# A change to a kernel

A Trainium2 kernel in Tile. Each change is traced through the code before it is run; then its result is given, and at the end why.

## The inputs

The reference program's inputs, by name, type and shape:

~~~text
x: float32 [8, 512, 256]
ctx_768: float32 [8, 64, 192]
mask_BxS2_bk0: bool [8, 64]
mask_BxS_bf1: bool [8, 512]
mask_BxS2_bf1: bool [8, 64]
L0_xattn_W_q: float32 [256, 512]
L0_xattn_W_k: float32 [192, 512]
L0_xattn_W_v: float32 [192, 512]
L0_xattn_W_o: float32 [512, 256]
L0_xattn_b_o: float32 [256]
L0_ffn_expert_sel: float32 [16, 256]
L0_ffn_keys: float32 [16, 256, 64]
L0_ffn_values: float32 [16, 64, 256]
L0_ffn_route_scale: float32 [1]
L1_xattn_Wq: float32 [256, 128]
L1_xattn_Wk: float32 [192, 128]
L1_xattn_Wv: float32 [192, 256]
L1_xattn_W_film_in: float32 [256, 512]
L1_xattn_b_film_in: float32 [512]
L1_xattn_W_film_out: float32 [256, 512]
L1_xattn_b_film_out: float32 [512]
L1_xattn_g_norm_in: float32 [256]
L1_xattn_b_norm_in: float32 [256]
L1_xattn_g_norm_out: float32 [256]
L1_xattn_b_norm_out: float32 [256]
L1_xattn_g_ffn: float32 [256]
L1_xattn_b_ffn: float32 [256]
L1_xattn_W1: float32 [256, 1024]
L1_xattn_b1: float32 [1024]
L1_xattn_W2: float32 [1024, 256]
L1_xattn_b2: float32 [256]
L1_xattn_log_dt: float32 [256]
L1_xattn_A_re: float32 [256, 64]
L1_xattn_A_im: float32 [256, 64]
L1_xattn_C_re: float32 [256, 64]
L1_xattn_C_im: float32 [256, 64]
L1_xattn_D_skip: float32 [256]
L1_xattn_mod_gate: float32 []
L1_ffn_gate_w: float32 [8, 256]
L1_ffn_ln_gamma: float32 [256]
L1_ffn_ln_beta: float32 [256]
L1_ffn_fc1s: float32 [8, 1024, 256]
L1_ffn_b1s: float32 [8, 1024]
L1_ffn_fc2s: float32 [8, 256, 1024]
L1_ffn_b2s: float32 [8, 256]
~~~

## The kernel

This version passes the check below. Parts that the changes do not touch are left out, as marked.

~~~python
import math
from types import SimpleNamespace
from contextlib import ExitStack
import concourse.bass as bass
import concourse.tile as tile
from concourse import mybir
from concourse._compat import with_exitstack
from concourse.masks import make_identity
F32 = mybir.dt.float32
I32 = mybir.dt.int32
U8 = mybir.dt.uint8
F16 = mybir.dt.float16
BF16 = mybir.dt.bfloat16
AF = mybir.ActivationFunctionType
ALU = mybir.AluOpType
AX = mybir.AxisListType
PSUM = bass.MemoryType.PSUM
DRAM = bass.MemoryType.DRAM
P = 128
B, S, D = 8, 512, 256
NT = B * S
TPB = S // P
NTILE = NT // P
SC, DC = 64, 192
H0, H1 = 8, 4
NE0, NE1 = 16, 8
FF = 1024
NF = FF // P
NSTATE = 64
KTOP0 = 4
KTOP1 = 32
CAP = NT // NE1
NQ = CAP // P
ROW = D + NE1
EPS = 1e-5
FMAX = 3.4028234663852886e38
PAD = -1e30
LISTED = 8192
TOK_SHIFT = 2048.0
IN_TIME = (0, 1, 3, 2)
SEARCH_ROUNDS = 13
BUILD_STEPS = 175
ROUND = 12582912.0
INV2PI = 1.0 / (2.0 * math.pi)
PI_A = 6.28125
PI_B = 2.0 * math.pi - PI_A
SIN_MAX = 3.1415925
LN2_A = 0.693359375
LN2_B = math.log(2.0) - LN2_A
@with_exitstack
def xattn_ffn_two_layers(ctx: ExitStack, tc: tile.TileContext, a: dict, out: bass.AP):
    nc = tc.nc
    def pool(stack, name, bufs=1, **kw):
        return stack.enter_context(tc.tile_pool(name=name, bufs=bufs, **kw))
    const = pool(ctx, "const")
    pt = [pool(ctx, "pt%d" % i, 1, space=PSUM) for i in range(2)]
    pm = [pool(ctx, "pm%d" % i, 2, space=PSUM) for i in range(2)]
    po = pool(ctx, "po", 2, space=PSUM)
    small = pool(ctx, "small", 4)
    dram = pool(ctx, "dram", 1, space=DRAM)
    turn = [0]
    def ps_t(i):
        return pt[i].tile([P, 512], F32, name="ps_t")
    def ps_m(i=None):
        if i is None:
            turn[0] += 1
            i = turn[0] % 2
        return pm[i].tile([P, 512], F32, name="ps_m")
    def ps_o():
        return po.tile([P, 512], F32, name="ps_o")
    def load(p, name, src, shape, dtype=F32, eng=None):
        t = p.tile(shape, dtype, name=name)
        (eng or nc.sync).dma_start(t, src)
        return t
    def spread_row(p, name, src, eng=None):
        return load(p, name, src.partition_broadcast(P), [P, src.shape[0]], F32, eng)
    def bcast(ap, shape):
        return ap.to_broadcast(shape)
    def of_half(h):
        return slice(0, TPB) if h is None else slice(h, TPB, 2)
    def js_of(h):
        return range(TPB)[of_half(h)]
    def tiles(b, h=None):
        s = of_half(h)
        return slice(b * TPB + s.start, b * TPB + s.stop, s.step)
    xr = a["x"].rearrange("(t p) d -> p t d", p=P)
    outr = out.rearrange("(t p) d -> p t d", p=P)
    mid_x = dram.tile([NT, D], F32, name="mid_x")
    midr = mid_x.rearrange("(t p) d -> p t d", p=P)
    tab = dram.tile([NT, ROW], F32, name="tab")
    tabr = tab.rearrange("(t p) d -> p t d", p=P)
    ident = const.tile([P, P], F32, name="ident")
    make_identity(nc, ident)
    ident_h = const.tile([P, P], BF16, name="ident_h")
    nc.vector.tensor_copy(ident_h, ident)
    mhalf = const.tile([P, 1], F32, name="mhalf")
    nc.gpsimd.memset(mhalf, -0.5)
    Kf = const.tile([P, 12, D], F32, name="Kf")
    scores = const.tile([P, NTILE, NE1], F32, name="scores")
    def key_bias(p, src, name):
        m8 = p.tile([P, B * SC], U8, name=name + "_u8")
        nc.scalar.dma_start(m8, src.partition_broadcast(P))
        mb = p.tile([P, B * SC], F32, name=name)
        nc.vector.tensor_scalar(mb, m8, 1.0, FMAX, ALU.subtract, ALU.mult)
        return mb
    def inv_sqrt(dst, var):
        nc.gpsimd.tensor_scalar(dst, var, EPS, None, ALU.add)
        nc.gpsimd.tensor_tensor(dst, dst, bcast(mhalf, dst.shape), ALU.pow)
    class Norm:
        def __init__(self, name, twice=False, scale_only=False):
            self.mv = const.tile([P, NTILE, 2], F32, name="mv_" + name)
            self.rs = const.tile([P, NTILE], F32, name="rs_" + name)
            self.nm = None if scale_only else const.tile([P, NTILE], F32, name="nm_" + name)
            self.r2 = const.tile([P, NTILE], F32, name="r2_" + name) if twice else None
        def rows(self, src, t):
            st = small.tile([P, 6], F32, name="bnst")
            nc.vector.bn_stats(st, src)
            nc.vector.bn_aggr(self.mv[:, t, :], st)
        def close(self, b, h=None, shift=True):
            sl = tiles(b, h)
            inv_sqrt(self.rs[:, sl], self.mv[:, sl, 1])
            if self.nm is not None and shift:
                nc.vector.scalar_tensor_tensor(
                    self.nm[:, sl], self.mv[:, sl, 0], -1.0, self.rs[:, sl], ALU.mult, ALU.mult
                )
            if self.r2 is not None:
                r2 = self.r2[:, sl]
                nc.gpsimd.tensor_tensor(r2, self.rs[:, sl], self.rs[:, sl], ALU.mult)
                nc.gpsimd.tensor_tensor(r2, r2, self.mv[:, sl, 1], ALU.mult)
                inv_sqrt(r2, r2)
        def apply(self, dst, src, t):
            nc.scalar.activation(
                dst, src, AF.Identity, bias=self.nm[:, t : t + 1], scale=self.rs[:, t : t + 1]
            )
    n_a0, n_f0 = Norm("a0", scale_only=True), Norm("f0", scale_only=True)
    n_f1, n_out = Norm("f1"), Norm("out")
    n_a1, n_z = Norm("a1", True), Norm("z", True)
    def transposed(i, dst, rows, evict=None):
        n = len(rows) * P
        for k in range(D // P):
            ps = ps_t((i + k) % 2 if i > 1 else i)
            for j, r in enumerate(rows):
                nc.tensor.transpose(ps[:, j * P : (j + 1) * P], r[:, k * P : (k + 1) * P], ident)
            if evict is None:
                nc.scalar.copy(dst[:, k, :], ps[:, :n])
            else:
                evict(dst[:, k, :], ps[:, :n], k)
    def mm(ps, pairs):
        n = len(pairs)
        for i, (lhsT, rhs) in enumerate(pairs):
            nc.tensor.matmul(ps, lhsT, rhs, start=(i == 0), stop=(i == n - 1))
    center = [const.tile([P, P], F32, name="center%d" % i) for i in range(2)]
    nc.vector.tensor_scalar(center[0], ident, 1.0 / D, None, ALU.subtract)
    nc.gpsimd.memset(center[1], -1.0 / D)
    def centered(w, n):
        for c in range(0, n, 512):
            cols = slice(c, min(c + 512, n))
            pss = []
            for m in range(2):
                ps = ps_m()[:, : cols.stop - c]
                mm(ps, [(center[(k + m) % 2], w[:, k, cols]) for k in range(2)])
                pss.append(ps)
            for m in range(2):
                nc.vector.tensor_copy(w[:, m, cols], pss[m])
    def emit(parts):
        due = []
        for i, (g, n, t0, t1) in enumerate(parts):
            due += [(t0 + (t1 - t0) * (k + 0.5) / n, i) for k in range(n)]
        for _, i in sorted(due):
            next(parts[i][0], None)
        for p in parts:
            assert next(p[0], "done") == "done", p
    def two_layers(first, rhs, n=TPB):
        acc = [ps_o() for _ in range(n // 2)]
        for f in range(NF):
            h = first(f)
            yield
            for j in range(n):
                nc.tensor.matmul(
                    acc[j // 2][:, (j % 2) * D : (j % 2 + 1) * D],
                    h[:, j * P : (j + 1) * P],
                    rhs[:, f, :],
                    start=(f == 0 and j % 2 == 0),
                    stop=(f == NF - 1 and j % 2 == 1),
                )
            yield
        return [v.rearrange("p (i d) -> p i d", i=2) for v in acc]
    eb = pool(ctx, "early_b")
    kblk = eb.tile([P, B, H1, SC], F32, name="kblk")
    nc.gpsimd.memset(kblk, 0.0)
    V1T = eb.tile([P, 2, B * SC], F32, name="V1T")
    sr, sl = ExitStack(), ExitStack()
    fw = pool(sr, "f0_c", side="right")
    xa = pool(sr, "xa", 3, side="right")
    f0t = pool(sr, "f0_t", 2, side="right")
    xs = {}
    xt = pool(sl, "xt", 2)
    xts = {}
    xTr = a["xT"].rearrange("(k p) t -> p k t", p=P)
    def load_x(b):
        xs[b] = xa.tile([P, TPB, D], F32, name="xa")
        nc.sync.dma_start(xs[b], xr[:, tiles(b), :])
    def load_xT(b):
        xts[b] = xt.tile([P, 2, S], F32, name="xT")
        nc.sync.dma_start(xts[b], xTr[:, :, b * S : (b + 1) * S])
    cw = pool(sl, "a0_c")
    M0 = cw.tile([P, 2, B, H0, SC], F32, name="M0")
    VO = cw.tile([P, B, H0 // 2, D], F32, name="VO")
    with ExitStack() as s0:
# ... lines 210 to 227 left out
        kT = wp.tile([P, 4, B * SC], F32, name="kT")
        vT = wp.tile([P, 4, B * SC], F32, name="vT")
        sq = wp.tile([P, 4], F32, name="sq")
# ... lines 231 to 236 left out
        for w, dst in ((wk, kT), (wv, vT)):
            for m in range(4):
                ps = ps_m()
                mm(ps, [(w[:, c, m * P : (m + 1) * P], ctxT[:, c, :]) for c in range(2)])
                nc.scalar.copy(dst[:, m, :], ps)
        for h in range(H0):
            r0 = 64 * (h % 2)
# ... lines 244 to 260 left out
        for h in range(H1):
            r = slice(32 * h, 32 * h + 32)
            nc.scalar.copy(kblk[r, :, h, :], ps[r].rearrange("p (b j) -> p b j", b=B))
        for m in range(2):
            ps = ps_m()
            mm(ps, [(wv1[:, c, m * P : (m + 1) * P], ctxT[:, c, :]) for c in range(2)])
            nc.scalar.copy(V1T[:, m, :], ps)
    centered(keys, FF)
    centered(selT, NE0)
    spread = fw.tile([3 * NE0, NF, P], BF16, name="spread")
    with ExitStack() as st:
        sp_i = pool(st, "f0_i").tile([3 * NE0, FF], I32, name="sp_i")
# ... lines 273 to 275 left out
    def conv_kernel(stack):
        kg = pool(stack, "kg")
        shp = [P, D]
        dskip = kg.tile([1, D], F32, name="dskip")
        Kt = kg.tile([P, TPB, D], F32, name="Kt")
        jv = kg.tile([P, 32], F32, name="jv")
        hv = kg.tile([P, 16], F32, name="hv")
        ph = kg.tile([P, 1], F32, name="ph")
        av = kg.tile(shp, F32, name="av")
        bv = kg.tile(shp, F32, name="bv")
        uc = kg.tile(shp, F32, name="uc")
        us = kg.tile(shp, F32, name="us")
        U = kg.tile([P, D // 2, 16], F32, name="U")
        kts = []
        def tt(o, i0, i1, op, eng=nc.vector):
            tc.keep_in_program_order(eng.tensor_tensor(o, i0, i1, op))
        def ts(o, i0, s1, s2, op0, op1=ALU.bypass, eng=nc.vector):
            tc.keep_in_program_order(eng.tensor_scalar(o, i0, s1, s2, op0, op1))
        def reduced(k, w):
            ts(k, w, INV2PI, ROUND, ALU.mult, ALU.add)
            yield
            ts(k, k, ROUND, None, ALU.subtract)
            yield
            nc.vector.scalar_tensor_tensor(w, k, -PI_A, w, ALU.mult, ALU.add)
            yield
            nc.vector.scalar_tensor_tensor(w, k, -PI_B, w, ALU.mult, ALU.add)
            yield
            ts(w, w, SIN_MAX, -SIN_MAX, ALU.min, ALU.max)
        def params():
            nc.sync.dma_start(dskip, a["D_skip"].rearrange("(o d) -> o d", o=1))
            nc.gpsimd.iota(jv, [[1, 32]], base=0, channel_multiplier=0, allow_small_or_imprecise_dtypes=True)
            nc.gpsimd.iota(hv, [[32, 16]], base=0, channel_multiplier=0, allow_small_or_imprecise_dtypes=True)
            nc.gpsimd.memset(ph[0:64], math.pi / 2)
            nc.gpsimd.memset(ph[64:128], 0.0)
            with ExitStack() as sp:
                yield from params_in(pool(sp, "kp"))
            kts.append(pool(stack, "kt"))
        def params_in(kp):
# ... lines 314 to 318 left out
            k, r, p, dt, den, t2 = (kp.tile(shp, F32, name="kp_%d" % i) for i in range(6))
            ki = kp.tile(shp, I32, name="kp_i")
# ... lines 321 to 331 left out
            ts(ki, k, 127.0, 8388608.0, ALU.add, ALU.mult)
            tt(dt, p, ki.bitcast(F32), ALU.mult)
            tt(av, dt, are, ALU.mult)
            tt(bv, dt, aim, ALU.mult)
            yield
            em1, wb, wh = k, r, p
# ... lines 338 to 349 left out
            nc.scalar.activation(wh, wh, AF.Sin)
            q, er, ei = dt, wh, wb
            tt(q, wh, wh, ALU.mult)
            yield
# ... lines 354 to 358 left out
            nc.vector.scalar_tensor_tensor(ei, em1, 1.0, wb, ALU.add, ALU.mult)
            nr, ni, t1 = dt, ldt, k
            tt(nr, cre, er, ALU.mult)
            tt(t1, cim, ei, ALU.mult)
# ... lines 363 to 388 left out
        def u_part(c):
# ... lines 390 to 393 left out
            def per_d(v):
                return bcast(v[:, dsl].unsqueeze(2), shape)
            hb = bcast(hv.unsqueeze(1), shape)
            e = kts[0].tile(shape, F32, name="k_e")
            w = kts[0].tile(shape, F32, name="k_w")
            cs = kts[0].tile(shape, F32, name="k_c")
# ... lines 400 to 404 left out
            yield from reduced(kts[0].tile(shape, F32, name="k_k"), w)
# ... lines 406 to 420 left out
        def v_part(c):
# ... lines 422 to 425 left out
            def per_d(v):
                return bcast(v[:, dsl].unsqueeze(2), shape)
            jb = bcast(jv.unsqueeze(1), shape)
            e = kts[0].tile(shape, F32, name="k_e")
            w = kts[0].tile(shape, F32, name="k_w")
# ... lines 431 to 437 left out
            yield from reduced(kts[0].tile(shape, F32, name="k_k"), w)
# ... lines 439 to 449 left out
        def transform():
            FW = []
            for j, name in enumerate(("k_e", "k_w", "k_c", "k_k")):
                FW.append(kts[0].tile([P, 1024], F32, name=name))
                nc.sync.dma_start(FW[-1], a["FW"].rearrange("(j p) k -> p j k", p=P)[:, j, :])
            tt(Kt[0:1, 0, :], Kt[0:1, 0, :], dskip, ALU.add)
            for f in range(8):
                ps = ps_m()
                mm(ps[:, :D], [(FW[j][:, f * P : (f + 1) * P], Kt[:, j, :]) for j in range(TPB)])
                nc.scalar.copy(Kf[:, f, :], ps[:, :D])
                yield
            nc.vector.tensor_copy(Kf[:, 8:12, :], Kf[:, 0:4, :])
# ... lines 462 to 471 left out
    def attend0(b):
        xb, xT = xs[b], xts.pop(b)
        for j in range(TPB):
            n_a0.rows(xb[:, j, :], b * TPB + j)
            nc.gpsimd.tensor_tensor(xb[:, j, :], xb[:, j, :], bo, ALU.add)
        n_a0.close(b)
        yield
        def weights(j):
# ... lines 480 to 487 left out
            sc = a0t.tile([P, H0, SC], F32, name="sc", bufs=4)
# ... lines 489 to 496 left out
            mx = small.tile([P, H0], F32, name="mx0")
            nc.vector.tensor_reduce(mx, sc, AX.X, ALU.max)
            nc.vector.tensor_tensor(sc, sc, bcast(mx.unsqueeze(2), [P, H0, SC]), ALU.subtract)
            nc.scalar.activation(sc, sc, AF.Exp)
            sm = small.tile([P, H0], F32, name="sm0")
            nc.vector.tensor_reduce(sm, sc, AX.X, ALU.add)
            nc.vector.reciprocal(sm, sm)
            nc.gpsimd.tensor_tensor(sc, sc, bcast(sm.unsqueeze(2), [P, H0, SC]), ALU.mult)
            return sc
        def values(j, sc):
            pe = ps_t(0)
            scf = sc.rearrange("p h j -> p (h j)")
            for q in range(4):
                nc.tensor.transpose(pe[:, q * P : (q + 1) * P], scf[:, q * P : (q + 1) * P], ident)
            eT = a0t.tile([P, 4, P], F32, name="eT")
            nc.scalar.copy(eT.rearrange("p q t -> p (q t)"), pe)
            ps = ps_m(0)
            mm(ps[:, :D], [(eT[:, q, :], VO[:, b, q, :]) for q in range(4)])
            nc.vector.tensor_tensor(xb[:, j, :], ps[:, :D], xb[:, j, :], ALU.add)
            n_f0.rows(xb[:, j, :], b * TPB + j)
        scs = {}
        for j in range(TPB + 2):
            if j < TPB:
                scs[j] = weights(j)
                yield
            if j > 1:
                values(j - 2, scs.pop(j - 2))
                yield
        n_f0.close(b)
    routed = {}
    def route0(b):
        xb = xs[b]
        xT = f0t.tile([P, 2, S], F32, name="xT0")
        transposed(1, xT, [xb[:, j, :] for j in range(TPB)])
        yield
        psr = ps_m(1)
        for j in range(TPB):
            mm(
                psr[:, j * NE0 : (j + 1) * NE0],
                [(xT[:, k, j * P : (j + 1) * P], selT[:, k, :]) for k in range(2)],
            )
        NP = NE0 + 8 - KTOP0
        lg = f0t.tile([P, TPB, NP], F32, name="lg")
        nc.gpsimd.memset(lg[:, :, NE0:NP], PAD)
        rs = n_f0.rs[:, tiles(b)]
        nc.vector.tensor_tensor(
            lg[:, :, 0:NE0],
            psr[:, : TPB * NE0].rearrange("p (j e) -> p j e", j=TPB),
            bcast(rs.unsqueeze(2), [P, TPB, NE0]),
            ALU.mult,
        )
        w = f0t.tile([P, TPB, NE0], F32, name="w")
        nc.scalar.activation(w, lg[:, :, 0:NE0], AF.Exp, scale=-1.0)
        nc.vector.tensor_scalar(w, w, 1.0, None, ALU.add)
        nc.vector.reciprocal(w, w)
        m8 = f0t.tile([P, TPB, 8], F32, name="m8")
        wrk = f0t.tile([P, TPB, NP], F32, name="wrk")
        for j in range(TPB):
            nc.vector.max(m8[:, j, :], lg[:, j, :])
        nc.vector.memset(m8[:, :, KTOP0:8], PAD)
        for j in range(TPB):
            nc.vector.match_replace(wrk[:, j, :], m8[:, j, :], lg[:, j, :], 2.0 * PAD)
        sel = f0t.tile([P, TPB, NE0], F32, name="sel")
        nc.vector.tensor_tensor(sel, wrk[:, :, 0:NE0], lg[:, :, 0:NE0], ALU.not_equal)
        nc.vector.tensor_tensor(w, w, sel, ALU.mult)
        sm = small.tile([P, TPB], F32, name="sm1")
        nc.vector.tensor_reduce(sm, w, AX.X, ALU.add)
        nc.vector.tensor_scalar(sm, sm, 1e-9, None, ALU.max)
        nc.vector.reciprocal(sm, sm)
        nc.vector.scalar_tensor_tensor(sm, sm, rsc, rs, ALU.mult, ALU.mult)
        nc.vector.tensor_tensor(w, w, bcast(sm.unsqueeze(2), [P, TPB, NE0]), ALU.mult)
        w3 = f0t.tile([P, TPB, 3, NE0], BF16, name="w3")
        for i in range(3):
            nc.vector.tensor_copy(w3[:, :, i, :], w)
            if i < 2:
                nc.vector.tensor_tensor(w, w, w3[:, :, i, :], ALU.subtract)
        yield
        pw = pt[1].tile([P, 1024], BF16, name="ps_t")
        for j in range(TPB):
            nc.tensor.transpose(
                pw[: 3 * NE0, j * P : (j + 1) * P], w3[:, j].rearrange("p i e -> p (i e)"), ident_h
            )
        wT = f0t.tile([3 * NE0, S], BF16, name="wT")
        nc.scalar.copy(wT, pw[: 3 * NE0, :S])
        routed[b] = xT, wT
    def experts0(b):
        xb = xs[b]
        xT, wT = routed.pop(b)
        def first(f):
            ps = ps_m(1)
            mm(ps, [(keys[:, k, f * P : (f + 1) * P], xT[:, k, :]) for k in range(2)])
            wB = ps_m(1)
            mm(wB, [(spread[:, f, :], wT)])
            h = f0t.tile([P, S], F32, name="hT", bufs=3)
            nc.scalar.activation(h, ps, AF.Relu)
            nc.vector.tensor_tensor(h, h, wB, ALU.mult)
            return h
        for i, acc in enumerate((yield from two_layers(first, vals))):
            pair = xb[:, 2 * i : 2 * i + 2, :]
            nc.vector.tensor_tensor(pair, acc, pair, ALU.add)
            for j in (2 * i, 2 * i + 1):
                n_a1.rows(xb[:, j, :], b * TPB + j)
        n_a1.close(b)
        nc.sync.dma_start(midr[:, tiles(b), :], xb)
    build = conv_kernel(sl)
    def staged(b):
        load_x(b)
        yield
    def staged_T(b):
        load_xT(b)
        yield
    ns = SimpleNamespace()
    s2l, s2r = ExitStack(), ExitStack()
    def convolving():
        sl.close()
        ns.xb_p = pool(ctx, "xb", 4)
        ns.xi_p = pool(ctx, "xi", 4)
        a1c = ns.a1c = pool(s2l, "a1_c")
        ns.wq1 = load(a1c, "wq1", a["Wq1"].rearrange("(k p) n -> p k n", p=P), [P, 2, P])
        centered(ns.wq1, P)
        nc.vector.tensor_scalar(ns.wq1, ns.wq1, 1.0 / math.sqrt(32.0), None, ALU.mult)
        gate = ns.gate = spread_row(a1c, "gate", a["mod_gate"])
        ns.mb1 = key_bias(a1c, a["mask2"], "mb1")
        tm8 = load(a1c, "tm8", a["tmask"], [P, NTILE], U8)
        ns.tm = a1c.tile([P, NTILE], F32, name="tm")
        nc.vector.tensor_scalar(ns.tm, tm8, 1.0 / H1, None, ALU.mult)
        with ExitStack() as st:
            tmp = pool(st, "a1_w")
            gb = [spread_row(tmp, n, a[n]) for n in ("g_in", "b_in")]
            ns.films = {
                "in": film_weights(tmp, "W_fi", "b_fi", "Fin", gb),
                "out": film_weights(tmp, "W_fo", "b_fo", "Fout"),
            }
        ns.FX = load(a1c, "FX", a["FX"].rearrange("(j p) k -> p j k", p=P), [P, 2, 1024])
        ns.a1t = pool(s2l, "a1_t", 2)
        ns.cvt = pool(s2l, "cv_t", 2)
    def dense():
        sr.close()
        late = pool(s2r, "late", side="right")
        ns.IW = load(late, "IW", a["IW"].rearrange("(f p) t -> p f t", p=P), [P, 8, 2 * P])
        ns.w1 = load(late, "w1", a["W1"].rearrange("(k p) n -> p k n", p=P), [P, 2, FF])
        ns.w2 = load(late, "w2", a["W2"].rearrange("(c p) n -> p c n", p=P), [P, NF, D])
        ns.gff = load(late, "gff", a["g_ffn"], [P, 2])
        ns.bff = load(late, "bff", a["b_ffn"], [P, 2])
        ns.b1 = load(late, "b1", a["b1"], [P, NF])
        ns.b2 = spread_row(late, "b2", a["b2"])
        ns.gout = spread_row(late, "gout", a["g_out"])
        ns.bout = spread_row(late, "bout", a["b_out"])
        ns.gwT = load(late, "gwT", a["gwT"].rearrange("(k p) n -> p k n", p=P), [P, 2, NE1])
        centered(ns.gwT, NE1)
        ns.f1t = pool(s2r, "f1_t", 2, side="right")
        ns.zt_p = pool(s2r, "z_t", side="right")
    def film_weights(tmp, wname, bname, name, gb=None):
        w = load(ns.a1c, name + "_w", a[wname].rearrange("(k p) n -> p k n", p=P), [P, 2, 2 * D])
        brow = ns.a1c.tile([65, 2 * D], F32, name=name + "_b")
        nc.sync.dma_start(brow[64:65, :], a[bname].rearrange("(o d) -> o d", o=1))
        nc.vector.tensor_scalar(brow[64:65, :], brow[64:65, :], ns.gate[64:65, :], None, ALU.mult)
        nc.vector.tensor_scalar(brow[64:65, :D], brow[64:65, :D], 1.0, None, ALU.add)
        nc.vector.tensor_scalar(w, w, ns.gate, None, ALU.mult)
        if gb is not None:
            for rows, v in ((slice(0, P), w), (slice(64, 65), brow[64:65].unsqueeze(1))):
                n = rows.stop - rows.start
                s, h = v[:, :, :D], v[:, :, D:]
                g, b_ = (bcast(t[rows].unsqueeze(1), [n, v.shape[1], D]) for t in gb)
                t = tmp.tile([P, 2, D], F32, name=name + "_t")[rows, : v.shape[1]]
                nc.vector.tensor_tensor(t, s, b_, ALU.mult)
                nc.vector.tensor_tensor(h, h, t, ALU.add)
                nc.vector.tensor_tensor(s, s, g, ALU.mult)
        return w, brow
    def film(which, b):
        w, brow = ns.films[which]
        ps = ps_m(0)
        mm(ps[0:SC, :], [(V1T[:, k, b * SC : (b + 1) * SC], w[:, k, :]) for k in range(2)])
        F = ns.a1t.tile([65, 2 * D], F32, name="F" + which, bufs=1)
        nc.scalar.copy(F[0:SC, :], ps[0:SC, :])
        nc.gpsimd.tensor_copy(F[64:65, :], brow[64:65, :])
        return F
    xbs, xis, ams = {}, {}, {}
    def attend1(b):
        xb = xbs[b] = ns.xb_p.tile([P, TPB, D], F32, name="xb")
        nc.sync.dma_start(xb, midr[:, tiles(b), :])
        xi = xis[b] = ns.xi_p.tile([P, TPB, D], F32, name="xi")
        uT = ns.a1t.tile([P, 2, S], F32, name="uT", bufs=1)
        transposed(0, uT, [xb[:, j, :] for j in range(TPB)])
        psq = ps_m(0)
        mm(psq, [(ns.wq1[:, k, :], uT[:, k, :]) for k in range(2)])
        qT = ns.a1t.tile([P, S], F32, name="qT", bufs=1)
        nc.scalar.copy(qT, psq)
        yield
        am = ns.a1t.tile([P, TPB, SC], F32, name="am", bufs=1)
        scs = []
        for j in range(TPB):
            ps = ps_m(0)
            mm(
                ps[:, : H1 * SC],
                [(qT[:, j * P : (j + 1) * P], kblk[:, b].rearrange("p h j -> p (h j)"))],
            )
            sc = ns.a1t.tile([P, H1, SC], F32, name="sc1", bufs=5)
            nc.vector.scalar_tensor_tensor(
                sc,
                ps[:, : H1 * SC].rearrange("p (h j) -> p h j", h=H1),
                n_a1.rs[:, b * TPB + j : b * TPB + j + 1],
                bcast(ns.mb1[:, b * SC : (b + 1) * SC].unsqueeze(1), [P, H1, SC]),
                ALU.mult,
                ALU.add,
            )
            scs.append(sc)
        yield
        ex = ns.a1t.tile([P, TPB, H1, SC], F32, name="ex", bufs=1)
        chosen = {}
        def weights(j):
            e = ex[:, j]
            nc.gpsimd.tensor_tensor(e, e, chosen.pop(j), ALU.mult)
            sm = small.tile([P, H1], F32, name="sm2")
            nc.vector.tensor_reduce(sm, e, AX.X, ALU.add)
            nc.vector.reciprocal(sm, sm)
            t = b * TPB + j
            nc.vector.tensor_scalar(sm, sm, ns.tm[:, t : t + 1], None, ALU.mult)
            nc.vector.tensor_scalar(am[:, j, :], e[:, 0, :], sm[:, 0:1], None, ALU.mult)
            for h in range(1, H1):
                nc.vector.scalar_tensor_tensor(
                    am[:, j, :], e[:, h, :], sm[:, h : h + 1], am[:, j, :], ALU.mult, ALU.add
                )
        for j in range(TPB):
            sc = scs[j]
            wrk = ns.a1t.tile([P, H1, SC], F32, name="wrk1", bufs=2)
            for i in range(0, KTOP1, 8):
                top = small.tile([P, H1, 8], F32, name="top")
                for h in range(H1):
                    m8 = top[:, h, :]
                    src = sc if i == 0 else wrk
                    nc.vector.max(m8, src[:, h, :])
                    nc.vector.match_replace(wrk[:, h, :], m8, src[:, h, :], -FMAX)
                if i == 0:
                    nc.gpsimd.tensor_tensor(
                        ex[:, j], sc, bcast(top[:, :, 0:1], [P, H1, SC]), ALU.subtract
                    )
                    if j == TPB - 1:
                        nc.scalar.activation(ex, ex, AF.Exp)
                elif j == TPB - 1:
                    weights(i // 8 - 1)
                yield
            chosen[j] = ns.a1t.tile([P, H1, SC], BF16, name="in1", bufs=5)
            nc.vector.tensor_tensor(chosen[j], wrk, sc, ALU.not_equal)
        weights(TPB - 1)
        yield
        Fin = film("in", b)
        pa = ps_t(0)
        for j in range(TPB):
            nc.tensor.transpose(pa[0:SC, j * P : (j + 1) * P], am[:, j, :], ident)
        amT = ams[b] = ns.a1t.tile([65, S], F32, name="amT")
        nc.scalar.copy(amT[0:SC, :], pa[0:SC, :])
        nc.gpsimd.memset(amT[64:65, :], 1.0)
        for j in range(TPB):
            t = b * TPB + j
            ps = ps_m(0)
            mm(ps, [(amT[:, j * P : (j + 1) * P], Fin)])
            v = xi[:, j, :]
            n_a1.apply(v, xb[:, j, :], t)
            nc.vector.scalar_tensor_tensor(v, v, n_a1.r2[:, t : t + 1], ps[:, :D], ALU.mult, ALU.mult)
            nc.vector.tensor_tensor(v, v, ps[:, D:], ALU.add)
    Kf8 = Kf[:, 0:8, :].rearrange("p (c f) d -> p f c d", c=2)
    KfX = Kf[:, 4:12, :].rearrange("p (c f) d -> p f c d", c=2)
    def convolve(b):
        xb, xi, amT = xbs[b], xis[b], ams.pop(b)
        Fout = film("out", b)
        fold = [ns.cvt.tile([P, 2, D], F32, name="fold%d" % i, bufs=1) for i in range(2)]
        nc.vector.tensor_tensor(fold[0], xi[:, 0:2, :], xi[:, 2:4, :], ALU.add)
        nc.gpsimd.tensor_tensor(fold[1], xi[:, 0:2, :], xi[:, 2:4, :], ALU.subtract)
        yield
        yf = [None] * 8
        for f in range(4):
            ps = ps_m(0)
            for c in range(2):
                mm(
                    ps[:, c * D : (c + 1) * D],
                    [
                        (ns.FX[:, h, (4 * c + f) * P : (4 * c + f + 1) * P], fold[(c + f // 2) % 2][:, h, :])
                        for h in range(2)
                    ],
                )
            xf = ps.rearrange("p (c d) -> p c d", c=2)
            for o, (kk, op) in enumerate(((Kf8, ALU.subtract), (KfX, ALU.add))):
                t = ns.cvt.tile([P, 2, D], F32, name="t%d" % o)
                nc.vector.tensor_tensor(t, xf, kk[:, f], ALU.mult)
                y = ns.cvt.tile([P, D], F32, name="yf", bufs=10)
                nc.gpsimd.tensor_tensor(y, t[:, 0, :], t[:, 1, :], op)
                yf[4 * o + f] = y
            yield
        for h in range(2):
            ps = ps_m(0)
            for i, part in enumerate(((0, 1, 6, 7), (4, 5, 2, 3))):
                mm(ps[:, i * D : (i + 1) * D], [(ns.IW[:, f, h * P : (h + 1) * P], yf[f]) for f in part])
            yield
            even = ns.cvt.tile([P, D], F32, name="even")
            nc.scalar.copy(even, ps[:, :D])
            for j, op in ((h, ALU.add), (h + 2, ALU.subtract)):
                t = b * TPB + j
                yv = ns.cvt.tile([P, D], F32, name="yv")
                nc.vector.tensor_tensor(yv, even, ps[:, D:], op)
                u = ns.cvt.tile([P, D], F32, name="u")
                n_a1.apply(u, xb[:, j, :], t)
                psf = ps_m(0)
                mm(psf, [(amT[:, j * P : (j + 1) * P], Fout)])
                nc.vector.tensor_tensor(yv, yv, psf[:, :D], ALU.mult)
                nc.vector.tensor_tensor(yv, yv, psf[:, D:], ALU.add)
                nc.gpsimd.tensor_tensor(xi[:, j, :], yv, u, ALU.add)
                n_f1.rows(xi[:, j, :], t)
                yield
            if b == B - 1:
                n_f1.close(b, h)
        if b < B - 1:
            n_f1.close(b)
    def dense1(b, h=None):
        xb, xi, js = xbs[b], xis[b], js_of(h)
        n = len(js)
        hn = ns.f1t.tile([P, TPB, D], F32, name="hn", bufs=1)
        for i, j in enumerate(js):
            n_f1.apply(hn[:, i, :], xi[:, j, :], b * TPB + j)
            nc.gpsimd.tensor_tensor(xi[:, j, :], xi[:, j, :], ns.b2, ALU.add)
        def affine(dst, src, k):
            nc.scalar.activation(dst, src, AF.Identity, bias=ns.bff[:, k : k + 1], scale=ns.gff[:, k : k + 1])
        hT = ns.f1t.tile([P, 2, S], F32, name="hT1")[:, :, : n * P]
        transposed(1, hT, [hn[:, i, :] for i in range(n)], affine)
        yield
        for j in js:
            nc.gpsimd.tensor_tensor(xb[:, j, :], xb[:, j, :], ns.bout, ALU.add)
        def first(f):
            ps = ps_m(1)[:, : n * P]
            mm(ps, [(ns.w1[:, k, f * P : (f + 1) * P], hT[:, k, :]) for k in range(2)])
            g = ns.f1t.tile([P, S], F32, name="gT", bufs=4)[:, : n * P]
            nc.scalar.activation(g, ps, AF.Gelu, bias=ns.b1[:, f : f + 1])
            return g
        for i, acc in enumerate((yield from two_layers(first, ns.w2, n))):
            pair = js[2 * i : 2 * i + 2]
            rows = xi[:, pair[0] : pair[-1] + 1 : pair.step, :]
            nc.vector.tensor_tensor(rows, acc, rows, ALU.add)
            for j in pair:
                n_out.rows(xi[:, j, :], b * TPB + j)
        n_out.close(b, h, shift=h is None)
    zs = {}
    def settle(b, h=None):
        xb, xi, js = xbs[b], xis[b], js_of(h)
        if b not in zs:
            zs[b] = ns.zt_p.tile([P, TPB, D], F32, name="z")
        for j in js:
            t = b * TPB + j
            r = ns.zt_p.tile([P, D], F32, name="r_out", bufs=2)
            if h is None:
                n_out.apply(r, xi[:, j, :], t)
                nc.gpsimd.tensor_tensor(r, r, ns.gout, ALU.mult)
                nc.vector.tensor_tensor(xb[:, j, :], xb[:, j, :], r, ALU.add)
            else:
                nc.vector.scalar_tensor_tensor(
                    r, xi[:, j, :], n_out.mv[:, t, 0:1], ns.gout, ALU.subtract, ALU.mult
                )
                nc.vector.scalar_tensor_tensor(
                    xb[:, j, :], r, n_out.rs[:, t : t + 1], xb[:, j, :], ALU.mult, ALU.add
                )
            n_z.rows(xb[:, j, :], t)
            yield
        n_z.close(b, h)
        for j in js:
            n_z.apply(zs[b][:, j, :], xb[:, j, :], b * TPB + j)
    zTs, zts = {}, {}
    def offer(b, h=None):
        xb, z, js = xbs[b], zs[b], js_of(h)
        if b not in zTs:
            zTs[b] = ns.zt_p.tile([P, TPB // 2, 2, 2 * P], F32, name="zT")
            zts[b] = ns.zt_p.tile([P, TPB, ROW], F32, name="zt")
        for g in range(2) if h is None else [h]:
            transposed(1, zTs[b][:, g], [xb[:, j, :] for j in js_of(g)])
        yield
        for j in js:
            nc.gpsimd.tensor_tensor(xb[:, j, :], xb[:, j, :], z[:, j, :], ALU.add)
        zt = zts[b]
        ps = ps_m(1)
        for j in js:
            mm(
                ps[:, j * NE1 : (j + 1) * NE1],
                [(zTs[b][:, j % 2, k, j // 2 * P : (j // 2 + 1) * P], ns.gwT[:, k, :]) for k in range(2)],
            )
        lg = small.tile([P, TPB, NE1], F32, name="lg1")
        part = of_half(h)
        nc.vector.tensor_tensor(
            lg[:, part],
            ps[:, : TPB * NE1].rearrange("p (j e) -> p j e", j=TPB)[:, part],
            bcast(n_z.rs[:, tiles(b, h)].unsqueeze(2), [P, len(js), NE1]),
            ALU.mult,
        )
        nc.scalar.activation(lg[:, part], lg[:, part], AF.Tanh)
        sc = scores[:, b * TPB : (b + 1) * TPB, :]
        for i, j, n, di in {None: ((0, 0, 2, 1), (2, 3, 1, 1), (3, 2, 1, 1)), 0: ((0, 0, 2, 3),), 1: ((1, 1, 2, 1),)}[h]:
            dj = 1 if h is None else 2
            to, fr = slice(i, i + (n - 1) * di + 1, di), slice(j, j + (n - 1) * dj + 1, dj)
            nc.vector.tensor_scalar(sc[:, to, :], lg[:, fr, :], 1.0, 0.5, ALU.add, ALU.mult)
            nc.gpsimd.tensor_copy(zt[:, fr, D:], sc[:, to, :])
        for j in js:
            t = b * TPB + j
            nc.scalar.activation(zt[:, j, :D], z[:, j, :], AF.Identity, scale=n_z.r2[:, t : t + 1])
        sl = tiles(b, h)
        nc.sync.dma_start(outr[:, sl, :], xb[:, part])
        nc.sync.dma_start(tabr[:, sl, :], zt[:, part])
    def once(action):
        action()
        yield
    def fc_weights(e):
        f1 = ns.wpool.tile([P, 2, FF], F32, name="fc1")
        nc.sync.dma_start(f1, a["fc1T"][e].rearrange("(k p) n -> p k n", p=P))
        f2 = ns.wpool.tile([P, NF, D], F32, name="fc2")
        nc.sync.dma_start(f2, a["fc2T"][e].rearrange("(c p) n -> p c n", p=P))
        return f1, f2
    def transposed_scores(h):
        pst = ps_t(0)
        nc.tensor.transpose(
            pst[:, :P], scores.rearrange("p t e -> p (t e)")[:, h * P : (h + 1) * P], ident
        )
        nc.vector.tensor_copy(ns.sT[:, h * P : (h + 1) * P], pst[:, :P])
    def constants(p):
        def iota(name, shape, dtype, pattern, base=0, mul=0):
            t = p.tile(shape, dtype, name=name)
            nc.gpsimd.iota(
                t, pattern, base=base, channel_multiplier=mul, allow_small_or_imprecise_dtypes=True
            )
            return t
        ns.iota_s = iota("iota_s", [P, P, NTILE], F16, [[1, P], [0, NTILE]])
        ns.qi = iota("qi", [P, NQ], F32, [[1, NQ]], base=LISTED // P)
        ns.tok = p.tile([P, NTILE], F32, name="tok")
        tok4 = ns.tok.rearrange("p (b i) -> p b i", i=TPB)
        for i, j in enumerate(IN_TIME):
            nc.gpsimd.iota(
                tok4[:, :, i],
                [[S, B]],
                base=j * P - int(TOK_SHIFT),
                channel_multiplier=1,
                allow_small_or_imprecise_dtypes=True,
            )
        ns.ones_h = p.tile([P, P], F16, name="ones_h")
        nc.gpsimd.memset(ns.ones_h, 1.0)
        ns.behind = []
        for i, sign in enumerate((1, -1)):
            t = p.tile([P, P], F16, name="behind%d" % i)
# ... lines 939 to 947 left out
        ns.same = p.tile([P, P], F16, name="same")
        nc.vector.tensor_scalar(ns.same, same_i, 0.0, None, ALU.is_equal)
        third = iota("third", [P, 3], F32, [[1, 3]], base=1)
        ns.step = p.tile([P, SEARCH_ROUNDS, 3], F32, name="step")
        for r in range(SEARCH_ROUNDS):
            nc.vector.tensor_scalar(ns.step[:, r, :], third, 2.0 ** (-1 - 2 * r), None, ALU.mult)
        ns.seg = p.tile([P, NE1, 2 * NTILE], F32, name="seg")
        nc.gpsimd.memset(ns.seg, 1.0)
        nc.gpsimd.memset(ns.seg[:, :, 0:1], 0.0)
    def ending():
        s2l.close()
        last = ns.last = pool(ctx, "last")
        ns.gam = load(last, "gam", a["gamma"], [P, 2])
        ns.bet = load(last, "bet", a["beta"], [P, 2])
        ns.bb1 = load(last, "bb1", a["b1s"], [P, NE1 * NF])
        ns.bb2 = last.tile([P, NE1, D], F32, name="bb2")
        nc.sync.dma_start(ns.bb2.rearrange("p e d -> p (e d)"), a["b2s"].partition_broadcast(P))
        ns.wpool = pool(ctx, "fc_w", 2)
        ns.fcs = {e: fc_weights(e) for e in range(2)}
        constants(last)
        ns.sT = last.tile([P, 2 * P], F32, name="sT")
        rehearsal = last.tile([P, D], F32, name="rehearsal")
        none = last.tile([P, 1], I32, name="none")
# ... lines 971 to 1014 left out
    thr = last.tile([P, 1], F32, name="thr")
    nc.vector.memset(thr, 0.0)
    for r in range(SEARCH_ROUNDS):
        cnt = small.tile([P, 3], F16, name="cnt")
        for i in range(3):
            ge = small.tile([P, 2 * P], F16, name="ge")
# ... lines 1021 to 1031 left out
        ok = small.tile([P, 3], F32, name="ok")
        taken = small.tile([P, 1], F32, name="taken")
# ... lines 1034 to 1038 left out
    slot = last.tile(shp, F16, name="slot")
    part = last.tile([P, 2, NE1, NTILE], I32, name="part")
    with ExitStack() as s7:
        sp = pool(s7, "sel_p")
        cat = sp.tile([P, NE1, 2, NTILE], F16, name="cat")
# ... lines 1044 to 1055 left out
        run = sp.tile([P, NE1, 2, NTILE], F32, name="run")
# ... lines 1057 to 1061 left out
        pos = sp.tile(shp, I32, name="pos")
# ... lines 1063 to 1068 left out
    def listed(e):
        shape = [P, NTILE, NQ]
        tokq = wk2.tile(shape, F16, name="tokq")
# ... lines 1072 to 1079 left out
        for g in range(2):
            ts = slice(g * n, (g + 1) * n)
            hot = wk2.tile([P, P, n], F16, name="hot%d" % g)
# ... lines 1083 to 1093 left out
        idx = wk2.tile([P, NQ], I32, name="idx", bufs=3)
        nc.vector.tensor_scalar(idx, pso[:, :NQ], TOK_SHIFT, None, ALU.add)
        ys = []
        for q in range(NQ):
            y = yp.tile([P, ROW], F32, name="y")
# ... lines 1099 to 1107 left out
    for e in range(NE1):
# ... lines 1109 to 1112 left out
        def affine(dst, src, k):
            nc.scalar.activation(
                dst, src, AF.Identity, bias=ns.bet[:, k : k + 1], scale=ns.gam[:, k : k + 1]
            )
        yT = wk2.tile([P, 2, CAP], F32, name="yT")
        transposed(2, yT, ys, affine)
        gT = wk2.tile([P, NF, CAP], F32, name="gT2")
        for f in range(NF):
            ps = ps_m()
            mm(ps, [(f1[:, k, f * P : (f + 1) * P], yT[:, k, :]) for k in range(2)])
            c = e * NF + f
            nc.scalar.activation(gT[:, f, :], ps, AF.Gelu_apprx_tanh, bias=ns.bb1[:, c : c + 1])
        for q in range(NQ):
            pso = ps_o()
            mm(pso[:, :D], [(gT[:, f, q * P : (q + 1) * P], f2[:, f, :]) for f in range(NF)])
            o = wk2.tile([P, D], F32, name="o", bufs=2 * NQ)
            nc.vector.tensor_tensor(o, pso[:, :D], ns.bb2[:, e, :], ALU.add)
# ... lines 1130 to 1139 left out
def _places():
    import numpy as np
    p = np.arange(P)
    return np.concatenate([p, P + p, S - 1 - p, S - P - 1 - p])
def _dft():
# ... lines 1145 to 1147 left out
    k = np.concatenate([np.arange(0, S, 2), np.arange(1, S, 2)])
    ki = k.copy()
    ki[0] = S
    fw = np.concatenate(
# ... lines 1152 to 1162 left out
def _layout(i):
    import numpy as np
    i = {k: np.asarray(v) for k, v in i.items()}
    def c(v):
        return np.ascontiguousarray(v)
    def cols(v):
        return c(v.reshape(-1, P).T)
    def twice(v):
        return c(np.concatenate([v.T, v.T], axis=0))
    fw, fx, iw = _dft()
    place = _places()
    return {
        "x": c(i["x"][:, place, :].reshape(NT, D)),
        "xT": c(i["x"][:, place, :].reshape(NT, D).T),
        "ctxT": c(i["ctx_768"].reshape(B * SC, DC).T),
        "mask0": c(i["mask_BxS2_bk0"].reshape(-1)),
# ... lines 1179 to 1224 left out
def kernel(**inputs):
# ... lines 1226 to 1229 left out
    args = {
        n: nc.dram_tensor(f"in_{n}", v.shape, mybir.dt.from_np(v.dtype), kind="ExternalInput").ap()
        for n, v in arrays.items()
    }
    out = nc.dram_tensor("out_0", (NT, D), F32, kind="ExternalOutput").ap()
    with tile.TileContext(nc, schedule_with_timeline_sim=True) as tc:
        xattn_ffn_two_layers(tc, args, out)
    r = run_bass_kernel_spmd(nc, [{f"in_{n}": v for n, v in arrays.items()}], core_ids=[0])
    y = r.results[0]["out_0"].reshape(B, S, D)
    back = y.copy()
    back[:, _places(), :] = y
    return back
~~~

## The check

Each version is built for the chip and then run in the instruction-level simulator with its race detector on. The run must end, and the outputs must be finite and agree with the reference within bounds. A version can fail by a data race, a semaphore race, a deadlock, NaN or inf, wrong values, a read of memory that it has not written, or a refusal by the build. The simulator fills memory that was never written with NaN and refuses most reads of bytes that still belong to an earlier tile. Tile gives a tile its slot at its first write; tiles of one tag take their slots in the order in which the code first writes them, while other ready work may be reordered; a deadlock over slots is found when the kernel is built.

## Change 1, to the kernel above

~~~diff
--- before.py
+++ after.py
@@ -9,6 +9,7 @@
 F32 = mybir.dt.float32
 I32 = mybir.dt.int32
 U8 = mybir.dt.uint8
+U16 = mybir.dt.uint16
 F16 = mybir.dt.float16
 BF16 = mybir.dt.bfloat16
 AF = mybir.ActivationFunctionType
@@ -87,6 +88,7 @@
     outr = out.rearrange("(t p) d -> p t d", p=P)
     mid_x = dram.tile([NT, D], F32, name="mid_x")
     midr = mid_x.rearrange("(t p) d -> p t d", p=P)
+    mid_h = dram.tile([NT, 2 * D], BF16, name="mid_h")
     tab = dram.tile([NT, ROW], F32, name="tab")
     tabr = tab.rearrange("(t p) d -> p t d", p=P)
     ident = const.tile([P, P], F32, name="ident")
@@ -598,6 +600,15 @@
                 n_a1.rows(xb[:, j, :], b * TPB + j)
         n_a1.close(b)
         nc.sync.dma_start(midr[:, tiles(b), :], xb)
+        x2 = xb.rearrange("p j d -> p (j d)").bitcast(U16).rearrange("p (j d i) -> p j d i", j=TPB, i=2)
+        for i in range(2):
+            for j in range(0, TPB, 2):
+                xh = f0t.tile([P, 2, D], BF16, name="xh", bufs=1)
+                nc.scalar.copy(xh.bitcast(U16), x2[:, j : j + 2, :, i])
+                t = b * TPB + j
+                nc.sync.dma_start(
+                    mid_h.rearrange("(t p) d -> p t d", p=P)[:, t : t + 2, i * D : (i + 1) * D], xh
+                )
     build = conv_kernel(sl)
     def staged(b):
         load_x(b)
@@ -677,7 +688,17 @@
         nc.sync.dma_start(xb, midr[:, tiles(b), :])
         xi = xis[b] = ns.xi_p.tile([P, TPB, D], F32, name="xi")
         uT = ns.a1t.tile([P, 2, S], F32, name="uT", bufs=1)
-        transposed(0, uT, [xb[:, j, :] for j in range(TPB)])
+        u2 = uT.rearrange("p k t -> p (k t)").bitcast(U16).rearrange("p (k n i) -> p k n i", k=2, i=2)
+        for k in range(D // P):
+            uh = ns.a1t.tile([P, 2, S], BF16, name="uh", bufs=1)
+            for i in range(2):
+                nc.sync.dma_start(
+                    uh[:, i, :],
+                    mid_h[b * S : (b + 1) * S, i * D + k * P : i * D + (k + 1) * P],
+                    transpose=True,
+                )
+            for i in range(2):
+                nc.scalar.copy(u2[:, k, :, i], uh[:, i].bitcast(U16))
         psq = ps_m(0)
         mm(psq, [(ns.wq1[:, k, :], uT[:, k, :]) for k in range(2)])
         qT = ns.a1t.tile([P, S], F32, name="qT", bufs=1)
@@ -824,7 +845,7 @@
         def first(f):
             ps = ps_m(1)[:, : n * P]
             mm(ps, [(ns.w1[:, k, f * P : (f + 1) * P], hT[:, k, :]) for k in range(2)])
-            g = ns.f1t.tile([P, S], F32, name="gT", bufs=4)[:, : n * P]
+            g = ns.f1t.tile([P, S], F32, name="gT", bufs=3)[:, : n * P]
             nc.scalar.activation(g, ps, AF.Gelu, bias=ns.b1[:, f : f + 1])
             return g
         for i, acc in enumerate((yield from two_layers(first, ns.w2, n))):
~~~

### Trace

1. The hunks, in order.
- Hunk 1 adds the name `U16`.
- Hunk 2 adds a DRAM tile `mid_h`, [4096, 512] bf16, in pool `dram`.
- Hunk 3, in `experts0`: a u16 view `x2` of `xb`, and four new tiles of tag `xh` ([128, 2, 256] bf16, pool `f0t`, bufs=1). Each gets a ScalarE copy and a store into `mid_h`.
- Hunk 4, in `attend1`: `transposed(0, uT, ...)` is removed (pool `pt[0]`). In its place come tag `uh` ([128, 2, 512] bf16, pool `a1t`, bufs=1), four transposing DMAs on `nc.sync`, and four ScalarE copies into a u16 view `u2` of `uT`.
- Hunk 5: tag `gT` in `f1t` goes from 4 slots to 3.

2. Shapes. `D // P` in `transposed` and the loads of shape `[P, 2, ...]` need two chunks of 128, so D = 256, as `B, S, D = 8, 512, 256` says. DC = 192 is the context width only. A row of `xb` is 4 × 256 fp32, or 2048 u16. `(j d i)` with j=4, i=2 gives d=256, and i=0 is the half at the lower address. `x2[:, j : j + 2, :, i]` is [128, 2, 256] with step 2, matching `xh.bitcast(U16)`.

3. Does the store cover `mid_h`? For b=0: (i=0, j=0) writes t=0:2, columns 0:256; (i=0, j=2) writes t=2:4, columns 0:256; (i=1, j=0) and (i=1, j=2) write the same tiles, columns 256:512. With `(t p) d -> p t d` the row is t·128+p, so rows 0:512 are whole. For b=3, t=12 and 14 give rows 1536:2048. For b=7, t=28 and 30 end at tile 32 = NTILE, row 4096. Each element is named once, in contiguous runs of 512 bytes.

4. The loads. For b=0, k=0: columns 0:128 (i=0) and 256:384 (i=1). For k=1: columns 128:256 and 384:512. For b=7, rows 3584:4096. A source [512, 128] transposed is [128, 512], the shape of `uh[:, i, :]`. Partition p of `uh[:, i, :]` holds half i of feature k·128+p, and column n is token j·128+r. The removed code placed token j·128+r at column `j * P` + r of `dst[:, k, :]`, so the layout agrees. `uT` is 1024 fp32, or 2048 u16, and `(k n i)` gives n=512. The copies for k=0,1 and i=0,1 write all 4096 bytes per partition before `mm(psq, ...)` reads them. Half i returns to position i.

5. Are the transposing DMAs legal? The Trainium skill's page "DMA: Bandwidth & Descriptors" asks for an HWDGE queue, an SBUF destination, a 2-byte float dtype, partitions in multiples of 16 and 32-byte alignment. Here the queue is `nc.sync`, the destination is `uh` in SBUF, the dtype is bf16, there are 128 partitions, and the offsets are 0 and 1024 bytes. Both sides are bf16, so no cast is involved. The page warns of two transposing streams. All four come from the sync queue, and no other `transpose=True` stands in the printed lines.

6. Is the read of `mid_h` ordered after its write? The same page says one queue does not order two DMAs. `mid_h` is a tile of pool `dram`, so Tile records the stores as writes and the loads as reads of one tile and emits the wait. This needs `experts0(b)` to be traced before `attend1(b)`. That order is set in left-out lines. The new stores sit in the same generator segment as `nc.sync.dma_start(midr[:, tiles(b), :], xb)`, with no `yield` between, and the loads sit in the same segment as `dma_start(xb, midr[...])`. So every store to `mid_h` for b is traced before its loads whenever `mid_x` is valid.

7. Do the ScalarE copies keep the bits? The Trainium skill's page "ScalarE: Activation LUTs" gives fp32 internal compute. Every u16 value up to 65535 is exact in fp32, and both operands of each copy are u16 views, so the integer returns unchanged. Operands start at even byte addresses and lie in SBUF, so the rule on narrow PSUM writes does not apply. The two interleaved copies into `u2` write disjoint bytes of one tile on one engine.

8. What does `mid_h` hold, read under its declared dtype? The low halves (i=0) are the 16 low mantissa bits of fp32 activations, close to uniform. As bf16, a pattern with all eight exponent bits set is inf or NaN: 2 × 128 of 65536 patterns, 1 in 256. The first `xh` has 128 × 512 = 65536 elements, so about 256 are inf or NaN. The copy writes them through `xh.bitcast(U16)`, but the next line, `nc.sync.dma_start(mid_h...[...], xh)`, reads `xh` as bf16 and writes a bf16 tile. The transposing load reads `mid_h` and writes `uh` as bf16 again. A plain DMA copy moves bytes, so on the chip the patterns return intact and `uT` equals the old one bit for bit. The check, though, counts NaN or inf on the way, and the simulator uses NaN as its mark for unwritten memory. Whether it inspects the float operands of a DMA, the Trainium skill does not say. The non-finite bf16 values themselves arise on every schedule, first at b=0, i=0, j=0 of `experts0`. No line closes this: the DMA operands are not viewed as integers.

9. Slots of `xh` and `uh`. With bufs=1, each `xh` waits for the store of the previous one, and that store waits on its own copy. The chain is copy, store, copy, store. `uh` for k=1 waits for the two copies of k=0, which need the `uT` slot. That slot is freed by `mm(psq, ...)` of the previous batch, which depends on no later `uh`. No cycle forms. `xb` is held longer, until the fourth copy, which only delays later work.

10. `gT` with 3 slots. In `two_layers`, `h = first(f)` is read by the matmuls of the same f. Tile f=3 takes the slot of f=0, whose matmuls need only the `ps_o` accumulators, and f=7 takes that of f=4. If the two halves of `dense1` interleave, each needs one live tile, so 3 suffices.

11. The removed block took with it eight PE transposes, two `ps_t(0)` tiles and two ScalarE evictions. The query matmul now waits on the copies into `uT`. Every other reader of `xb` waits on its load through its own read.

12. Space per partition. `xh` adds 1024 bytes, `uh` adds 2048, and `gT` gives back 2048. `f0t` is closed by `sr.close()` before `f1t` opens. While `a1t` and `f1t` are both live the net is 0. While `a1t` and `f0t` are both live the growth is 3072 bytes. The total cannot be formed, since several pools are in left-out lines, so a refusal for space stays possible.

13. Weighing. Indices, coverage, ordering and slots close. A refusal at build, for space or for the u16 operands, would come first but is shown by no printed line. The bf16-typed inf and NaN patterns in `xh`, `mid_h` and `uh` are certain, and they appear at the first store of batch 0. The outputs would be right if the bytes pass untouched, so a pass remains plausible. The forecast is that non-finite values are met on the way, at the first DMA of `xh`.

Verdict before the run: it produces NaN or inf (chance of passing: 38 in 100).

### Result

The version produced NaN or inf.

~~~text
NonfiniteError: xh_1131 has 257 nan elements, 0.39215087890625%
~~~

## Trying a fix

Step 8 found it. `xh_1131` is a tile of tag `xh`; its 257 flagged elements out of 128 × 512 = 65536 are 0.39215 percent, beside the 256 forecast. The repair declares `xh`, `mid_h` and `uh` as `U16`, so no transfer reads halves as floats.

~~~diff
--- before.py
+++ after.py
@@ -89,5 +89,5 @@
     mid_x = dram.tile([NT, D], F32, name="mid_x")
     midr = mid_x.rearrange("(t p) d -> p t d", p=P)
-    mid_h = dram.tile([NT, 2 * D], BF16, name="mid_h")
+    mid_h = dram.tile([NT, 2 * D], U16, name="mid_h")
     tab = dram.tile([NT, ROW], F32, name="tab")
     tabr = tab.rearrange("(t p) d -> p t d", p=P)
@@ -604,6 +604,6 @@
         for i in range(2):
             for j in range(0, TPB, 2):
-                xh = f0t.tile([P, 2, D], BF16, name="xh", bufs=1)
-                nc.scalar.copy(xh.bitcast(U16), x2[:, j : j + 2, :, i])
+                xh = f0t.tile([P, 2, D], U16, name="xh", bufs=1)
+                nc.scalar.copy(xh, x2[:, j : j + 2, :, i])
                 t = b * TPB + j
                 nc.sync.dma_start(
@@ -691,5 +691,5 @@
         u2 = uT.rearrange("p k t -> p (k t)").bitcast(U16).rearrange("p (k n i) -> p k n i", k=2, i=2)
         for k in range(D // P):
-            uh = ns.a1t.tile([P, 2, S], BF16, name="uh", bufs=1)
+            uh = ns.a1t.tile([P, 2, S], U16, name="uh", bufs=1)
             for i in range(2):
                 nc.sync.dma_start(
@@ -699,5 +699,5 @@
                 )
             for i in range(2):
-                nc.scalar.copy(u2[:, k, :, i], uh[:, i].bitcast(U16))
+                nc.scalar.copy(u2[:, k, :, i], uh[:, i])
         psq = ps_m(0)
         mm(psq, [(ns.wq1[:, k, :], uT[:, k, :]) for k in range(2)])
~~~

Every operand that carries a half becomes an integer, in which no pattern is NaN or inf, and `uT` gets the same bits back. Sizes, slots and waits stay as they were, and the failing run shows that the build accepted that space. The main risk is the transposing DMA: the build or the simulator may take only bf16 or fp16 there, though a 2-byte element moves the same way. A later fault that the first one hid is a smaller risk. Chance of passing: 77 in 100.

The patched version passed the check.

The run confirms that the simulator and the build take a `U16` transposing DMA and that the outputs agree; the patched version was not run on a chip. The patch only quiets the check: the same copies and DMAs move the same bytes. It gives up nothing of the change. The "256 forecast" counts inf as well as NaN; 254 of the patterns are NaN. No run tested `mid_h` or `uh` alone.

## Why change 1 failed

The rule comes from the message: NaN patterns that a DMA reads through a bf16 view stop the run, even where the bytes are only moved. Before the change `xb` went through the PE transposes as fp32, so no tile held a half of a value.

Only the checker is shown to object. By the Trainium skill's "DMA: Bandwidth & Descriptors", equal dtypes other than float32r mean no cast. That page lists bf16 and fp16 only for DMA transpose, so the `U16` transpose stays open on a chip.

The trace in hindsight. Step 8 decided it.

Step 8 left open whether the simulator objects to such patterns under a float dtype, and the message settles that it does. The message names neither the batch nor the instruction, so "first at b=0" and the first DMA of `xh` are not confirmed by it. The run began, so the space doubt of step 12 and the u16 doubt of step 13 are closed for the build. The patched version keeps `gT` at `bufs=3`, which supports step 10.

To carry over. When a change splits fp32 values into 16-bit halves, check the dtype of every view through which an instruction or a DMA reads the low halves. Under bf16 about 1 pattern in 256 is inf or NaN, and the check stopped on the NaN ones even though only bytes are moved.
